# A change to a kernel

A Trainium2 kernel in Tile for eight cores. Each change is traced through the code before it is run; then its result is given, and at the end why.

## The inputs

From the reference program:

~~~python
kernel_name = 'mk_prb_d1_jaxref_r4_c1c510'
~~~

The reference program's inputs, by name, type and shape, before any split over the cores:

~~~text
L0_attn_x: bfloat16 [4, 512, 512]
L0_attn_ln1_g: bfloat16 [512]
L0_attn_ln1_b: bfloat16 [512]
L0_attn_ln2_g: bfloat16 [512]
L0_attn_ln2_b: bfloat16 [512]
L0_attn_tm_g: bfloat16 [512]
L0_attn_tm_b: bfloat16 [512]
L0_attn_time_decay: bfloat16 [512]
L0_attn_time_first: bfloat16 [512]
L0_attn_Wk: bfloat16 [512, 512]
L0_attn_Wv: bfloat16 [512, 512]
L0_attn_Wr: bfloat16 [512, 512]
L0_attn_Wo: bfloat16 [512, 512]
L0_attn_bo: bfloat16 [512]
L0_attn_cm_g: bfloat16 [512]
L0_attn_cm_b: bfloat16 [512]
L0_attn_Wck: bfloat16 [512, 2048]
L0_attn_Wcv: bfloat16 [2048, 512]
L0_attn_Wcr: bfloat16 [512, 512]
L0_ffn_Wq: bfloat16 [512, 512]
L0_ffn_Wk: bfloat16 [512, 512]
L0_ffn_Wv: bfloat16 [512, 512]
L0_ffn_Wo: bfloat16 [512, 512]
L0_ffn_w_ln1: bfloat16 [512]
L0_ffn_w_ln2: bfloat16 [512]
L0_ffn_Wr: bfloat16 [8, 512]
L0_ffn_Wg: bfloat16 [8, 1024, 512]
L0_ffn_Wu: bfloat16 [8, 1024, 512]
L0_ffn_Wd: bfloat16 [8, 512, 1024]
~~~

## The kernel

This version passes the check below.

~~~python
import numpy as np
import concourse.bass as bass
from concourse import mybir
from concourse.masks import make_identity
F32 = mybir.dt.float32
BF = mybir.dt.bfloat16
HF = mybir.dt.float16
ACT = mybir.ActivationFunctionType
OP = mybir.AluOpType
AX = mybir.AxisListType.X
GROUPS = [list(range(8))]
H = 512
CAP = 96
NJ = CAP // 16
EC = 8 * CAP
NEG = -30000.0
def input_shard_spec():
    return {"L0_attn_x": (("core_a", "core_b"), None, None)}
def kernel(tc, ins, outs):
    nc = tc.nc
    from contextlib import ExitStack
    with ExitStack() as ctx:
        _body(tc, nc, ins, outs, ctx)
def _body(tc, nc, ins, outs, ctx):
    wp = ctx.enter_context(tc.sbuf_pool(name="wp", bufs=1))
    wk = ctx.enter_context(tc.sbuf_pool(name="wk", bufs=2))
    pp = ctx.enter_context(tc.psum_pool(name="pp", bufs=1))
    def T(shape, dt, name, tag=None):
        return wp.tile(shape, dt, name=name, tag=tag or name)
    def W(shape, dt, tag, bufs=2):
        return wk.tile(shape, dt, name=tag, tag=tag, bufs=bufs)
    def PS(shape=None, dt=F32, tag="pm"):
        return pp.tile(shape or [128, 512], dt, name=tag, tag=tag, bufs=2)
    def PF(shape=None, dt=F32):
        return PS(shape, dt, "pf")
    def PA():
        return pp.tile([128, 2, 512], F32, name="pa", tag="pa", bufs=2)
    def evac(eng, out, in_, scale=None, bias=None):
        if eng == "A":
            nc.scalar.activation(
                out=out, in_=in_, func=ACT.Identity if (bias is not None) else ACT.Copy,
                scale=1.0 if scale is None else scale, **({"bias": bias} if bias is not None else {}),
            )
        elif scale is None and bias is None:
            nc.vector.tensor_copy(out=out, in_=in_)
        elif bias is None:
            nc.vector.tensor_scalar(out=out, in0=in_, scalar1=scale, scalar2=None, op0=OP.mult)
        else:
            nc.vector.tensor_scalar(out=out, in0=in_, scalar1=scale, scalar2=bias, op0=OP.mult, op1=OP.add)
    blocks = []
    def open_block():
        blocks.append(tc.block(schedule_with_timeline_sim=True))
        blocks[-1].__enter__()
    def close_block():
        blocks.pop().__exit__(None, None, None)
    ENG = [mybir.EngineType.PE, mybir.EngineType.Activation, mybir.EngineType.DVE, mybir.EngineType.Pool, mybir.EngineType.SP]
    open_block()
    x_in = ins["L0_attn_x"]
    x_t = T([128, 4, H], BF, "x_t")
    for i in range(2):
        nc.sync.dma_start(out=x_t[:, 2 * i:2 * i + 2, :], in_=x_in[0, i * 256:(i + 1) * 256, :].rearrange("(t p) f -> p t f", p=128))
    pid_v = nc.vector.partition_id()
    ev_v = nc.s_assert_within(nc.vector.snap((pid_v // 2) * 2), 0, 6)
    half_v = nc.vector.snap(pid_v % 2)
    peer_v = nc.s_assert_within(nc.vector.snap(ev_v + 1 - half_v), 0, 7)
    own_v = nc.s_assert_within(nc.vector.snap(half_v * 256), 0, 256)
    oth_v = nc.s_assert_within(nc.vector.snap((1 - half_v) * 256), 0, 256)
    own2_v = nc.s_assert_within(nc.vector.snap(half_v * 2), 0, 2)
    pid_a = nc.scalar.partition_id()
    own2_g = nc.s_assert_within(nc.gpsimd.snap((nc.gpsimd.partition_id() % 2) * 2), 0, 2)
    pid_sp = nc.sync.partition_id()
    half_sp = nc.sync.snap(pid_sp % 2)
    own_off = nc.sync.snap(half_sp * 256)
    oth_off = nc.sync.snap((1 - half_sp) * 256)
    wqkvT = T([128, 3, 4, 256], BF, "wqkvT")
    for i, n in enumerate(("Wk", "Wq", "Wv")):
        nc.sync.dma_start_transpose(out=wqkvT[:, i], in_=ins["L0_ffn_" + n][bass.ds(own_off, 256), :])
    x_own = T([128, 2, H], BF, "x_own")
    nc.sync.dma_start(out=x_own[:], in_=x_in[0, bass.ds(own_off, 256), :].rearrange("(t p) f -> p t f", p=128))
    def behind(ld, after):
        if after is not None:
            tc.add_manual_dep(ld.ins, after.ins.name, mybir.DependencyInfo(mybir.DependencyClass.Sync, mybir.DependencyReason.DATA),
                              reason="keep the DMA queues free for the exchange")
    def load_w(name, k0, nk, cols, tag, after=None):
        t = T([128, nk, cols], BF, "w_%s_%d" % (name, k0), tag)
        behind(nc.sync.dma_start(out=t[:], in_=ins[name][k0 * 128:(k0 + nk) * 128, :].rearrange("(k p) f -> p k f", p=128)), after)
        return t
    rows = np.zeros((8, 128, 4), np.float32)
    for r in range(8):
        rows[r, :, 1] = float(r % 2)
        rows[r, :, 2] = 256.0 * (1 - r % 2)
    tab = nc.inline_tensor(rows)
    percore = T([128, 4], F32, "percore")
    hflag, decb = percore[:, 1:2], percore[:, 2:3]
    warm = T([1, 1], F32, "warm")
    nc.vector.memset(warm[:], 0.0)
    nc.scalar.activation(out=warm[:], in_=warm[:], func=ACT.Exp)
    vr1 = T([4, 128], BF, "vr1")
    nc.scalar.dma_start(out=vr1[:], in_=ins["L0_ffn_w_ln1"][:].rearrange("(c p) -> c p", p=128))
    nc.scalar.dma_start(out=percore[:], in_=tab[bass.ds(pid_a, 1), :, :].rearrange("o p f -> (o p) f"))
    def bcast_load(name, after=None):
        t = T([128, H], BF, "b_" + name)
        behind(nc.sync.dma_start(out=t[:], in_=ins[name][None, :].to_broadcast([128, H])), after)
        return t
    vec_names = ["L0_ffn_w_ln2", "L0_attn_tm_g", "L0_attn_tm_b", "L0_attn_cm_g", "L0_attn_cm_b", "L0_attn_time_first", "L0_attn_time_decay"]
    vrow = T([28, 128], BF, "vrow")
    for i, n in enumerate(vec_names):
        nc.scalar.dma_start(out=vrow[4 * i:4 * i + 4, :], in_=ins[n][:].rearrange("(c p) -> c p", p=128))
    wr_n = T([8, H], BF, "wr_n")
    nc.scalar.dma_start(out=wr_n[:], in_=ins["L0_ffn_Wr"][:, :])
    ln1g, ln1b = bcast_load("L0_attn_ln1_g"), bcast_load("L0_attn_ln1_b")
    woT = T([128, 4, H], BF, "woT")
    pe_sp = bass.ds(pid_sp, 1)
    wgT = T([128, 4, 1024], BF, "wgT")
    wuT = T([128, 4, 1024], BF, "wuT")
    wdT = T([128, 8, H], BF, "wdT")
    for i, off in enumerate((own_off, oth_off)):
        nc.sync.dma_start_transpose(out=woT[:, 2 * i:2 * i + 2, :], in_=ins["L0_ffn_Wo"][:, bass.ds(off, 256)])
    nc.sync.dma_start_transpose(out=wgT[:], in_=ins["L0_ffn_Wg"][pe_sp, :, :].rearrange("o t f -> (o t) f"))
    nc.sync.dma_start_transpose(out=wuT[:], in_=ins["L0_ffn_Wu"][pe_sp, :, :].rearrange("o t f -> (o t) f"))
    nc.sync.dma_start_transpose(out=wdT[:], in_=ins["L0_ffn_Wd"][pe_sp, :, :].rearrange("o t f -> (o t) f"))
    rwv = load_w("L0_attn_Wv", 0, 4, 512, "rwv")
    rwo = load_w("L0_attn_Wo", 0, 4, 512, "rwo")
    bo_r = T([1, H], BF, "bo_r")
    nc.sync.dma_start(out=bo_r[:], in_=ins["L0_attn_bo"][None, :])
    ident = T([128, 128], BF, "ident")
    make_identity(nc, ident[:])
    mhalf = T([128, 4], F32, "mhalf")
    nc.gpsimd.memset(mhalf[:], -0.5)
    wsrc = T([128, 512], BF, "wsrc")
    nc.vector.memset(wsrc[:], 0.0)
    def order(ld, prev):
        tc.add_manual_dep(ld.ins, prev.ins.name, mybir.DependencyInfo(mybir.DependencyClass.Sync, mybir.DependencyReason.DATA),
                          reason="engine order")
    def pe_warm(n, src, pool, prev=None):
        ps = pool()
        for i in range(n):
            m = nc.tensor.matmul(ps[:, 0:512], src[:, 0:128], src[:, 0:512], start=True, stop=True)
            if prev is not None and i == 0:
                order(m, prev)
    pe_warm(13, wsrc, PF)
    def stats(src_ap, mv_ap):
        st = W([128, 6], F32, "bnst", 4)
        nc.vector.bn_stats(out=st[:], in_=src_ap)
        nc.vector.bn_aggr(out=mv_ap, in_=st[:])
    def rstd(out, var, eps, n=1):
        t = W([128, 4], F32, "rst", 4)
        nc.gpsimd.tensor_scalar(out=t[:, 0:n], in0=var, scalar1=1.0, scalar2=eps, op0=OP.mult, op1=OP.add)
        nc.gpsimd.tensor_tensor(out=out, in0=t[:, 0:n], in1=mhalf[:, 0:n], op=OP.pow)
    I32 = mybir.dt.int32
    def rstd_v(out, var, eps, n):
        x = W([128, 2], F32, "nx", 2)
        y = W([128, 2], F32, "ny", 2)
        z = W([128, 2], F32, "nz", 2)
        x, y, z = x[:, 0:n], y[:, 0:n], z[:, 0:n]
        first = nc.vector.tensor_scalar(out=x, in0=var, scalar1=1.0, scalar2=eps, op0=OP.mult, op1=OP.add)
        nc.vector.tensor_scalar(out=z.bitcast(I32), in0=x.bitcast(I32), scalar1=1, scalar2=None, op0=OP.logical_shift_right)
        nc.vector.tensor_scalar(out=y.bitcast(I32), in0=z.bitcast(I32), scalar1=-1, scalar2=0x5F3759DF, op0=OP.mult, op1=OP.add)
        for it in range(2):
            nc.vector.scalar_tensor_tensor(out=z, in0=y, scalar=-0.5, in1=x, op0=OP.mult, op1=OP.mult)
            nc.vector.tensor_tensor(out=z, in0=z, in1=y, op=OP.mult)
            nc.vector.scalar_tensor_tensor(out=out if it else y, in0=z, scalar=1.5, in1=y, op0=OP.add, op1=OP.mult)
        return first
    mv0 = T([128, 4, 5], F32, "mv0")
    ah = T([128, 4, H], BF, "ah")
    def chain(out, var, e2, n):
        t = W([128, 4], F32, "rst", 4)
        nc.gpsimd.tensor_scalar(out=t[:, 0:n], in0=var, scalar1=1.0 + e2, scalar2=e2 * 1e-5, op0=OP.mult, op1=OP.add)
        nc.gpsimd.tensor_tensor(out=out, in0=t[:, 0:n], in1=mhalf[:, 0:n], op=OP.pow)
    for t0 in (0, 2):
        for t in (t0, t0 + 1):
            stats(x_t[:, t, :], mv0[:, t, 0:2])
        chain(mv0[:, t0:t0 + 2, 4], mv0[:, t0:t0 + 2, 1], 1e-5, 2)
    for t in range(4):
        nc.vector.tensor_scalar(out=ah[:, t, :], in0=x_t[:, t, :], scalar1=mv0[:, t, 0:1], scalar2=mv0[:, t, 4:5],
                                op0=OP.subtract, op1=OP.mult)
    rstd(mv0[:, :, 2], mv0[:, :, 1], 1e-5, 4)
    chain(mv0[:, :, 3], mv0[:, :, 1], 1e-12, 4)
    mvo = T([128, 2, 5], F32, "mvo")
    nc.gpsimd.tensor_copy(out=mvo[:], in_=mv0[:, bass.ds(own2_g, 2), :])
    m01 = T([128, 128], BF, "m01")
    nc.gpsimd.memset(m01[:], 1.0)
    nc.gpsimd.affine_select(out=m01[:], in_=m01[:], compare_op=OP.is_ge, fill=0.0, base=0, pattern=[[1, 128]], channel_multiplier=-1)
    tri = T([128, 128], BF, "tri")
    nc.gpsimd.memset(tri[:], 0.0)
    nc.gpsimd.affine_select(out=tri[:], in_=tri[:], compare_op=OP.is_ge, fill=1.0, base=0, pattern=[[-1, 128]], channel_multiplier=1)
    ones = T([128, 128], BF, "ones")
    nc.gpsimd.memset(ones[:], 1.0)
    tio = T([128, 256], F32, "tio")
    nc.gpsimd.iota(tio[:], pattern=[[-1, 256]], base=255, channel_multiplier=0, allow_small_or_imprecise_dtypes=True)
    iop = T([128, CAP, 8], BF, "iop")
    nc.gpsimd.iota(iop[:], pattern=[[1, CAP], [0, 8]], base=0, channel_multiplier=0, allow_small_or_imprecise_dtypes=True)
    ident16 = T([128, 128], HF, "ident16")
    nc.gpsimd.tensor_copy(out=ident16[:], in_=ident[:])
    ps = PS([128, 4], BF)
    nc.tensor.transpose(ps[:], vr1[:], ident[0:4, 0:4])
    w1v = T([128, 4], F32, "w1v")
    nc.vector.tensor_copy(out=w1v[:], in_=ps[:])
    pe_warm(3, wsrc, PF)
    ahT = T([128, 4, H], BF, "ahT")
    for t0 in range(0, 4, 2):
        ps = PS([128, 4, 256], BF)
        for t in range(2):
            if t0 + t:
                pe_warm(1, wsrc, PF)
            for c in range(4):
                nc.tensor.transpose(ps[:, c, t * 128:(t + 1) * 128], ah[:, t0 + t, c * 128:(c + 1) * 128], ident[:])
        for c in range(4):
            evac(("VVVA" if t0 == 0 else "VAVA")[c], ahT[:, c, t0 * 128:(t0 + 2) * 128], ps[:, c, :], scale=w1v[:, c:c + 1])
    vt_ps = PF([128, 28], BF)
    nc.tensor.transpose(vt_ps[:], vrow[:], ident[0:28, 0:28])
    vec = T([128, 7, 4], F32, "vec")
    nc.vector.tensor_copy(out=vec[:].rearrange("p a b -> p (a b)"), in_=vt_ps[:])
    w2v, tmg, tmb, cmg, cmb, tfv, tdv = [vec[:, i, :] for i in range(7)]
    omtf = T([128, 4], F32, "omtf")
    nc.gpsimd.tensor_scalar(out=omtf[:], in0=tfv, scalar1=-1.0, scalar2=1.0, op0=OP.mult, op1=OP.add)
    wo_n = T([128, 4, H], BF, "wo_n", "ah")
    for i, off in enumerate((own_off, oth_off)):
        nc.sync.dma_start(out=wo_n[:, :, i * 256:(i + 1) * 256], in_=ins["L0_ffn_Wo"][:, bass.ds(off, 256)].rearrange("(r p) f -> p r f", p=128))
    kT = T([128, 2, H], BF, "kT")
    qT = T([128, 2, H], BF, "qT")
    vv = T([128, 4, 8, 33], BF, "vv")
    nc.gpsimd.memset(vv[:, :, :, 32:33], 1.0)
    def qk_proj(c, pool):
        for m, dst in ((0, kT), (1, qT)):
            ps = pool()
            for k in range(4):
                nc.tensor.matmul(ps[:], wqkvT[:, m, k, c * 128:(c + 1) * 128], ahT[:, k, :], start=k == 0, stop=k == 3)
            evac("AV"[m], dst[:, c, :], ps[:])
    def v_proj(t0):
        ps = PF([128, 2, 256])
        for t in range(2):
            for k in range(4):
                nc.tensor.matmul(ps[:, t, :], ahT[:, k, (t0 + t) * 128:(t0 + t + 1) * 128], wqkvT[:, 2, k, :], start=k == 0, stop=k == 3)
        evac("V", vv[:, t0:t0 + 2, :, 0:32], ps[:].rearrange("p t (h d) -> p t h d", d=32))
    hN = T([128, 4, 256], BF, "hN")
    scale = 32.0 ** -0.5
    mm = nc.tensor.matmul
    SK = dict(skip_group_check=True)
    rcs = T([128, 4, 4, 2, 1], F32, "rcs")
    def attn_scores(ul, kq, qq):
        pt = {}
        for kbs in ((0,), (1, 3), (2,)):
            pa = PA()
            spans = []
            o = 0
            for kb in kbs:
                spans.append((kb, o))
                o += 512 - kb * 128
            for j in range(2):
                g = 32 * (2 * ul + j)
                for n, (kb, o0) in enumerate(spans):
                    w = 512 - kb * 128
                    mm(pa[:, j, o0:o0 + w], kq(g, kb * 128, kb * 128 + 128), qq(g, kb * 128, 512), start=n == 0,
                       stop=n == len(spans) - 1, **SK)
            p = W([128, 2, o], BF, "p%d" % kbs[0], 2)
            nc.scalar.activation(out=p[:], in_=pa[:, :, 0:o], func=ACT.Exp, scale=scale)
            for kb, o0 in spans:
                pt[kb] = (p, o0)
                nc.vector.tensor_tensor(out=p[:, :, o0:o0 + 128], in0=p[:, :, o0:o0 + 128],
                                        in1=m01[:].unsqueeze(1).to_broadcast([128, 2, 128]), op=OP.mult)
        return pt
    def attn_av(pt, vh, rc, hn):
        ou = PS([128, 4, 2, 33])
        first = True
        for j in range(2):
            for qt in range(4):
                for kb in range(qt + 1):
                    p, o0 = pt[kb]
                    a = o0 + (qt - kb) * 128
                    mm(ou[:, qt, j, :], p[:, j, a:a + 128], vh(kb, j), start=first, stop=kb == qt, **SK)
                    first = False
        nc.vector.reciprocal(out=rc, in_=ou[:, :, :, 32:33])
        nc.vector.tensor_tensor(out=hn.rearrange("p q (h d) -> p q h d", d=32),
                                in0=ou[:, :, :, 0:32], in1=rc.to_broadcast([128, 4, 2, 32]), op=OP.mult)
    def scores(u):
        c = u // 2
        return attn_scores(u % 2, lambda g, a, b: kT[g:g + 32, c, a:b], lambda g, a, b: qT[g:g + 32, c, a:b])
    def av(u, pt):
        attn_av(pt, lambda kb, j: vv[:, kb, 2 * u + j, :], rcs[:, u], hN[:, :, u * 64:(u + 1) * 64])
    kq_dram = nc.dram_tensor("kq_scratch", [2, 256, H], BF)
    hT = T([128, 4, 256], BF, "hT")
    hpay = T([128, 512], BF, "hpay")
    def heads_out():
        pss = [PS([128, H], BF) for _ in range(2)]
        for c in range(2):
            for t in range(4):
                nc.tensor.transpose(pss[c][:, t * 128:(t + 1) * 128], hN[:, t, c * 128:(c + 1) * 128], ident[:])
        for c in range(2):
            nc.vector.tensor_copy(out=hpay[:, c * 256:(c + 1) * 256], in_=pss[c][:, bass.ds(oth_v, 256)])
        for c in range(2):
            nc.vector.tensor_copy(out=hT[:, c, :], in_=pss[c][:, bass.ds(own_v, 256)])
    def exact_attention():
        maskw = T([128, 896], BF, "maskw")
        nc.gpsimd.memset(maskw[:], 0.0)
        nc.gpsimd.affine_select(out=maskw[:], in_=maskw[:], compare_op=OP.is_ge, fill=NEG, base=384, pattern=[[-1, 896]], channel_multiplier=1)
        for m, src in ((0, kT), (1, qT)):
            nc.sync.dma_start(out=kq_dram[m].rearrange("(c p) t -> p c t", p=128), in_=src[:])
        with tc.For_i(0, 8) as h:
            kqh = W([32, 2, H], BF, "p0", 2)
            nc.sync.dma_start(out=kqh[:], in_=kq_dram[:, bass.ds(h * 32, 32), :].rearrange("m p t -> p m t"))
            vh = W([128, 4, 32], BF, "tm", 2)
            nc.vector.tensor_copy(out=vh[:], in_=vv[:, :, bass.ds(h, 1), 0:32].rearrange("p k o d -> p k (o d)"))
            with tc.For_i(0, 4) as qt:
                qh = W([32, 128], BF, "aff", 2)
                nc.vector.tensor_copy(out=qh[:], in_=kqh[:, 1, bass.ds(qt * 128, 128)])
                ps = PF()
                mm(ps[:], qh[:], kqh[:, 0, :], start=True, stop=True)
                sc = W([128, H], F32, "p1", 2)
                nc.vector.tensor_tensor(out=sc[:], in0=ps[:], in1=maskw[:, bass.ds(384 - qt * 128, 512)], op=OP.add)
                st = W([128, 4], F32, "rst", 4)
                nc.vector.tensor_reduce(out=st[:, 0:1], in_=sc[:], axis=AX, op=OP.max)
                nc.vector.tensor_scalar(out=st[:, 1:2], in0=st[:, 0:1], scalar1=-scale, scalar2=None, op0=OP.mult)
                pr = W([128, H], BF, "p2", 2)
                nc.scalar.activation(out=pr[:], in_=sc[:], func=ACT.Exp, scale=scale, bias=st[:, 1:2], accum_out=st[:, 2:3])
                nc.vector.reciprocal(out=st[:, 3:4], in_=st[:, 2:3])
                ps = PF([128, H], BF)
                for kb in range(4):
                    nc.tensor.transpose(ps[:, kb * 128:(kb + 1) * 128], pr[:, kb * 128:(kb + 1) * 128], ident[:])
                prT = W([128, H], BF, "p2", 2)
                nc.vector.tensor_copy(out=prT[:], in_=ps[:])
                ps = PS([128, 32])
                for kb in range(4):
                    mm(ps[:], prT[:, kb * 128:(kb + 1) * 128], vh[:, kb, :], start=kb == 0, stop=kb == 3)
                nc.vector.tensor_scalar(out=hN[:, bass.ds(qt, 1), bass.ds(h * 32, 32)].rearrange("p o d -> p (o d)"), in0=ps[:],
                                        scalar1=st[:, 3:4], scalar2=None, op0=OP.mult)
    qk_proj(0, PS)
    pts = [scores(0)]
    v_proj(0)
    v_proj(2)
    qk_proj(1, PF)
    for u in range(1, 4):
        pts.append(scores(u))
        av(u - 1, pts[u - 1])
    av(3, pts[3])
    okc = T([128, 32], F32, "okc")
    okd = T([128, 32], F32, "okd")
    cnt = T([128, 1], F32, "cnt")
    cntb = T([128, 1], BF, "cntb")
    flag = T([1, 1], mybir.dt.int32, "flag")
    rcf = rcs[:].rearrange("p a b c d -> p (a b c d)")
    nc.vector.tensor_scalar(out=okc[:], in0=rcf, scalar1=1e-30, scalar2=None, op0=OP.is_ge)
    nc.vector.scalar_tensor_tensor(out=okd[:], in0=rcf, scalar=1e30, in1=okc[:], op0=OP.is_le, op1=OP.mult, accum_out=cnt[:])
    nc.vector.tensor_copy(out=cntb[:], in_=cnt[:])
    ps = PS([1, 1])
    nc.tensor.matmul(ps[:], cntb[:], ones[:, 0:1], start=True, stop=True)
    nc.vector.tensor_copy(out=flag[:], in_=ps[:])
    heads_out()
    wrT = T([128, 4, 8], HF, "wrT")
    ps = PF([128, 4, 8], BF)
    for k in range(4):
        nc.tensor.transpose(ps[:, k, :], wr_n[:, k * 128:(k + 1) * 128], ident[0:8, 0:8])
    for k in range(4):
        evac("V", wrT[:, k, :], ps[:, k, :], scale=w2v[:, k:k + 1])
    def affine_ln(src, mean, rs, g, b, dst):
        t = W([128, H], HF, "aff", 2)
        nc.gpsimd.tensor_scalar(out=t[:], in0=src, scalar1=mean, scalar2=rs, op0=OP.subtract, op1=OP.mult)
        nc.vector.tensor_tensor(out=t[:], in0=t[:], in1=g[:], op=OP.mult)
        nc.vector.tensor_tensor(out=t[:], in0=t[:], in1=b[:], op=OP.add)
        mv = W([128, 2], F32, "affmv", 2)
        stats(t[:], mv[:])
        rr = W([128, 1], F32, "affr", 2)
        rstd(rr[:], mv[:, 1:2], 1e-12)
        nc.vector.tensor_scalar(out=dst, in0=t[:], scalar1=mv[:, 0:1], scalar2=rr[:], op0=OP.subtract, op1=OP.mult)
    def to_chan(src, dst, g, b, engs):
        for c in range(4):
            ps = PF([128, 256], HF)
            for t in range(2):
                nc.tensor.transpose(ps[:, t * 128:(t + 1) * 128], src[:, t, c * 128:(c + 1) * 128], ident16[:])
            evac(engs[c], dst[:, c, 1:257], ps[:], scale=g[:, c:c + 1], bias=b[:, c:c + 1])
    xlh = T([128, 2, H], HF, "xlh")
    for t in range(2):
        affine_ln(x_own[:, t, :], mvo[:, t, 0:1], mvo[:, t, 3:4], ln1g, ln1b, xlh[:, t, :])
    xn = T([128, 2, H], HF, "xn")
    for t in range(2):
        nc.gpsimd.tensor_scalar(out=xn[:, t, :], in0=x_own[:, t, :], scalar1=mvo[:, t, 0:1], scalar2=mvo[:, t, 2:3],
                                op0=OP.subtract, op1=OP.mult)
    xlT = T([128, 4, 257], HF, "xlT")
    to_chan(xlh, xlT, tmg, tmb, "VVVV")
    okv = nc.values_load(flag[0:1, 0:1], engines=ENG, min_val=0, max_val=4096)
    close_block()
    with tc.If(okv < 4096, preferred_fallthrough_block=False):
        exact_attention()
        heads_out()
    open_block()
    hrec = T([128, 8, 512], BF, "hrec")
    with tc.collective(replica_groups=GROUPS, shared_outs=[hrec[:]], sems=1, stream="moe") as cc:
        inc = cc.remote_dma_broadcast_einops(hrec[:], hpay[:],
                                             remote_sem=cc.sems[0], repeat="R p f -> S p R f")
        cc.wait_inc(cc.sems[0], inc, acquire=[hrec[:]])
    w2h = T([128, 4, 8], HF, "w2h")
    ps = PF([128, 4, 8])
    for c in range(4):
        for k in range(4):
            nc.tensor.matmul(ps[:, c, :], wo_n[:, k, c * 128:(c + 1) * 128], wrT[:, k, :], start=k == 0, stop=k == 3)
    nc.vector.tensor_copy(out=w2h[:], in_=ps[:])
    xnT = T([128, 4, 256], HF, "xnT")
    for c0 in range(0, 4, 2):
        ps = PF([128, 2, 256], HF)
        for c in range(2):
            for t in range(2):
                nc.tensor.transpose(ps[:, c, t * 128:(t + 1) * 128], xn[:, t, (c0 + c) * 128:(c0 + c + 1) * 128], ident16[:])
        evac("V", xnT[:, c0:c0 + 2, :], ps[:])
    decbias = T([128, 4], F32, "decbias")
    nc.vector.tensor_scalar(out=decbias[:], in0=tdv, scalar1=decb, scalar2=None, op0=OP.mult)
    dec = T([128, 4, 256], HF, "dec")
    for c in range(4):
        nc.scalar.activation(out=dec[:, c, :], in_=tio[:], func=ACT.Exp, scale=tdv[:, c:c + 1], bias=decbias[:, c:c + 1])
    pay1 = T([128, 8], F32, "pay1")
    def rwv_proj(c, prev=None):
        ps = PF([128, 256])
        for k in range(4):
            m = nc.tensor.matmul(ps[:], rwv[:, k, c * 128:(c + 1) * 128], xlT[:, k, 1:257], start=k == 0, stop=k == 3)
            if prev is not None and k == 0:
                order(m, prev)
        jk = W([128, 256], F32, "jk", 1)
        nc.vector.scalar_tensor_tensor(out=jk[:], in0=ps[:], scalar=1.0, in1=dec[:, c, :], op0=OP.mult, op1=OP.mult,
                                       accum_out=pay1[:, c:c + 1])
    rwv_proj(0)
    rwv_proj(1)
    mixT = T([128, 4, 256], HF, "mixT")
    for c in range(4):
        tm = W([128, 256], HF, "tm", 2)
        nc.vector.tensor_scalar(out=tm[:, 1:256], in0=xlT[:, c, 1:256], scalar1=omtf[:, c:c + 1], scalar2=None, op0=OP.mult)
        nc.vector.scalar_tensor_tensor(out=mixT[:, c, 1:256], in0=xlT[:, c, 2:257], scalar=tfv[:, c:c + 1], in1=tm[:, 1:256], op0=OP.mult, op1=OP.add)
    h_arrived = nc.vector.tensor_copy(out=hT[:, 2:4, :], in_=hrec[:, bass.ds(peer_v, 1), :].rearrange("p o (c t) -> p (o c) t", c=2))
    ssq = T([128, 2], F32, "ssq")
    r2 = T([128, 2], F32, "r2")
    xr = T([128, 2, H], BF, "xr")
    lg = PF([128, 2, 8])
    for t in range(2):
        for k in range(4):
            nc.tensor.matmul(lg[:, t, :], xnT[:, k, t * 128:(t + 1) * 128], wrT[:, k, :], start=t + k == 0, stop=False, **SK)
    for k in range(4):
        for t in range(2):
            nc.tensor.matmul(lg[:, t, :], hT[:, k, t * 128:(t + 1) * 128], w2h[:, k, :], start=False, stop=k == 3, **SK)
    lgs = T([128, 2, 8], F32, "lgs")
    nc.vector.tensor_copy(out=lgs[:], in_=lg[:])
    xps = []
    for t in range(2):
        ps = PS()
        xps.append(ps)
        nc.tensor.matmul(ps[:], ident16[:], xn[:, t, :], start=True, stop=False)
        for k in range(4):
            nc.tensor.matmul(ps[:], hT[:, k, t * 128:(t + 1) * 128], woT[:, k, :], start=False, stop=k == 3)
        junk = W([128, H], BF, "p2", 2)
        nc.scalar.activation(out=junk[:], in_=ps[:], func=ACT.Square, accum_out=ssq[:, t:t + 1])
    t2s = T([128, 2], F32, "t2s")
    nc.gpsimd.tensor_scalar(out=t2s[:], in0=ssq[:], scalar1=1.0 / H, scalar2=1e-5, op0=OP.mult, op1=OP.add)
    nc.gpsimd.tensor_tensor(out=r2[:], in0=t2s[:], in1=mhalf[:, 0:2], op=OP.pow)
    for t in range(2):
        evac("VA"[t], xr[:, t, :], xps[t][:], scale=r2[:, t:t + 1])
    top = T([128, 2, 8], F32, "top")
    for t in range(2):
        nc.vector.max(out=top[:, t, :], in_=lgs[:, t, :])
    mask = T([128, 2, 8], BF, "mask")
    cw = T([128, 2, 8], F32, "cw")
    ntop = T([128, 2], F32, "ntop")
    den = T([128, 2], F32, "den")
    nc.vector.tensor_tensor(out=mask[:], in0=lgs[:], in1=top[:, :, 1:2].to_broadcast([128, 2, 8]), op=OP.is_ge)
    posp = PF([128, 2, 8])
    nc.tensor.matmul(posp[:, 0, :], tri[:], mask[:, 0, :], start=True, stop=True)
    nc.tensor.matmul(posp[:, 1, :], tri[:], mask[:, 1, :], start=True, stop=False)
    pos_last = nc.tensor.matmul(posp[:, 1, :], ones[:], mask[:, 0, :], start=False, stop=True)
    posm = T([128, 2, 8], F32, "posm")
    nc.vector.tensor_scalar(out=posm[:], in0=mask[:], scalar1=-1000.0, scalar2=1000.0, op0=OP.mult, op1=OP.add)
    nc.vector.tensor_tensor(out=posm[:], in0=posm[:], in1=posp[:], op=OP.add)
    posb = T([128, 2, 8], BF, "posb")
    nc.vector.tensor_copy(out=posb[:], in_=posm[:])
    dsp = T([128, 2, CAP, 8], BF, "dsp")
    for t in range(2):
        dsp_last = nc.vector.tensor_tensor(out=dsp[:, t], in0=iop[:], in1=posb[:, t, :].unsqueeze(1).to_broadcast([128, CAP, 8]), op=OP.is_equal)
    rwv_proj(2, pos_last)
    rwv_proj(3, pos_last)
    nc.vector.tensor_copy(out=pay1[:, 4:8], in_=xlT[:, :, 256])
    rec1 = T([128, 8, 8], F32, "rec1")
    with tc.collective(replica_groups=GROUPS, shared_outs=[rec1[:]], sems=1, stream="rwkv") as cc:
        inc = cc.remote_dma_broadcast_einops(rec1[:], pay1[:], remote_sem=cc.sems[0], repeat="R p f -> S p R f")
        cc.wait_inc(cc.sems[0], inc, acquire=[rec1[:]])
    pair1 = T([128, 2, 8], F32, "pair1")
    p1_arrived = nc.vector.tensor_copy(out=pair1[:], in_=rec1[:, bass.ds(ev_v, 2), :])
    rwr = load_w("L0_attn_Wr", 0, 4, 512, "rwr", p1_arrived)
    pe_warm(6, junk, lambda: PA()[:, 0, :], pos_last)
    xs = T([128, 8, 4, CAP], BF, "xs")
    xe = T([128, 8, 4, CAP], BF, "xe")
    hc = CAP // 2
    for k in range(4):
        pa = PA() if k < 2 else None
        for s in range(2):
            ps = pa[:, s, 0:8 * hc] if k < 2 else (PF if k == 2 else PS)([128, 8 * hc])[:]
            for t in range(2):
                dis_last = nc.tensor.matmul(ps, xr[:, t, k * 128:(k + 1) * 128], dsp[:, t, s * hc:(s + 1) * hc, :], start=t == 0, stop=t == 1)
            evac("VA"[(k + s) % 2], xs[:, :, k, s * hc:(s + 1) * hc], ps.rearrange("p (i e) -> p e i", e=8), scale=w2v[:, k:k + 1])
    with tc.collective(replica_groups=GROUPS, shared_outs=[xe[:]], sems=1, stream="moe") as cc:
        inc = cc.remote_dma_broadcast_einops(xe[:].rearrange("p s k i -> p s (k i)"), xs[:].rearrange("p s k i -> p s (k i)"),
                                             remote_sem=cc.sems[0], rearrange="R p S f -> S p R f")
        cc.wait_inc(cc.sems[0], inc, acquire=[xe[:]])
    ovf = T([128, 2, 8], F32, "ovf")
    ocn = T([128, 1], F32, "ocn")
    ocb = T([128, 1], BF, "ocb")
    oflag = T([1, 1], mybir.dt.int32, "oflag")
    nc.vector.tensor_scalar(out=ovf[:], in0=posm[:], scalar1=CAP - 0.5, scalar2=None, op0=OP.is_ge)
    nc.vector.scalar_tensor_tensor(out=ovf[:], in0=posm[:], scalar=500.0, in1=ovf[:], op0=OP.is_le, op1=OP.mult, accum_out=ocn[:])
    nc.vector.tensor_copy(out=ocb[:], in_=ocn[:])
    ps = PS([1, 1])
    ov_last = nc.tensor.matmul(ps[:], ocb[:], ones[:, 0:1], start=True, stop=True)
    nc.vector.tensor_copy(out=oflag[:], in_=ps[:])
    vmx = T([128, 4], F32, "vmx")
    nc.vector.tensor_tensor(out=vmx[:], in0=pair1[:, 0, 0:4], in1=pair1[:, 1, 0:4], op=OP.add)
    vmb = T([128, 4, 128], BF, "vmb")
    nc.vector.tensor_copy(out=vmb[:], in_=vmx[:].unsqueeze(2).to_broadcast([128, 4, 128]))
    nc.vector.tensor_scalar(out=xlT[:, :, 0], in0=pair1[:, 0, 4:8], scalar1=hflag, scalar2=None, op0=OP.mult)
    tm0 = T([128, 4], F32, "tm0")
    tm1 = T([128, 4], F32, "tm1")
    nc.vector.tensor_tensor(out=tm0[:], in0=xlT[:, :, 0], in1=omtf[:], op=OP.mult)
    nc.vector.tensor_tensor(out=tm1[:], in0=xlT[:, :, 1], in1=tfv, op=OP.mult)
    nc.vector.tensor_tensor(out=mixT[:, :, 0], in0=tm0[:], in1=tm1[:], op=OP.add)
    ups = PF()
    for k in range(4):
        m = nc.tensor.matmul(ups[:], vmb[:, k, :], rwo[:, k, :], start=k == 0, stop=False)
        if k == 0:
            order(m, dis_last)
    nc.tensor.matmul(ups[:], ones[0:1, :], bo_r[:], start=False, stop=True)
    uh = T([128, H], HF, "uh")
    evac("A", uh[:], ups[:], scale=0.5)
    x2 = T([128, 2, H], HF, "x2")
    xch = T([128, 2, H], HF, "xch", "kT")
    mvx = T([128, 2, 2], F32, "mvx")
    mvy = T([128, 2, 2], F32, "mvy")
    rsx = T([128, 2], F32, "rsx")
    rsy = T([128, 2], F32, "rsy")
    affx = T([128, 2, H], HF, "affx", "xlh2")
    for t in range(2):
        ps = PF()
        for k in range(4):
            nc.tensor.matmul(ps[:], mixT[:, k, t * 128:(t + 1) * 128], rwr[:, k, :], start=k == 0, stop=k == 3)
        th = W([128, H], BF, "th", 2)
        nc.scalar.activation(out=th[:], in_=ps[:], func=ACT.Tanh, scale=0.5)
        tmp = W([128, H], HF, "tmpx", 2)
        nc.vector.scalar_tensor_tensor(out=tmp[:], in0=th[:], scalar=1.0, in1=uh[:], op0=OP.add, op1=OP.mult)
        nc.vector.tensor_tensor(out=x2[:, t, :], in0=tmp[:], in1=xn[:, t, :], op=OP.add)
        stats(x2[:, t, :], mvx[:, t, :])
    base = T([128, 2, H], F32, "base")
    for t in range(2):
        order(nc.vector.tensor_tensor(out=base[:, t, :], in0=xps[t][:], in1=x_own[:, t, :], op=OP.add), dsp_last)
    nc.vector.scalar_tensor_tensor(out=ntop[:], in0=top[:, :, 0], scalar=-1.0, in1=r2[:], op0=OP.mult, op1=OP.mult)
    for t in range(2):
        nc.scalar.activation(out=cw[:, t, :], in_=lgs[:, t, :], func=ACT.Exp, scale=r2[:, t:t + 1], bias=ntop[:, t:t + 1])
    nc.vector.tensor_tensor(out=cw[:], in0=cw[:], in1=mask[:], op=OP.mult)
    nc.vector.tensor_reduce(out=den[:], in_=cw[:], axis=AX, op=OP.add)
    nc.vector.reciprocal(out=den[:], in_=den[:])
    nc.vector.tensor_tensor(out=cw[:], in0=cw[:], in1=den[:].unsqueeze(2).to_broadcast([128, 2, 8]), op=OP.mult)
    nc.vector.tensor_tensor(out=ovf[:], in0=ovf[:], in1=cw[:], op=OP.mult)
    ov = nc.values_load(oflag[0:1, 0:1], engines=ENG, min_val=0, max_val=4096)
    close_block()
    with tc.If(ov > 0, preferred_fallthrough_block=False):
        xrT = T([128, 4, 256], BF, "xrT", "qT")
        for c0 in range(0, 4, 2):
            ps = PS([128, 2, 256], BF)
            for c in range(2):
                for t in range(2):
                    nc.tensor.transpose(ps[:, c, t * 128:(t + 1) * 128], xr[:, t, (c0 + c) * 128:(c0 + c + 1) * 128], ident[:])
            evac("V", xrT[:, c0:c0 + 2, :], ps[:])
        wgf, wuf = ins["L0_ffn_Wg"], ins["L0_ffn_Wu"]
        with tc.For_i(0, 8) as e:
            with tc.For_i(0, 8) as ic:
                gu = W([128, 2, H], BF, "p0", 2)
                dn = W([128, 4, 128], BF, "p2", 2)
                nc.sync.dma_start(out=gu[:, 0, :], in_=wgf[bass.ds(e, 1), bass.ds(ic * 128, 128), :].rearrange("o p f -> p (o f)"))
                nc.sync.dma_start(out=gu[:, 1, :], in_=wuf[bass.ds(e, 1), bass.ds(ic * 128, 128), :].rearrange("o p f -> p (o f)"))
                nc.sync.dma_start(out=dn[:], in_=ins["L0_ffn_Wd"][bass.ds(e, 1), :, bass.ds(ic * 128, 128)].rearrange("o (t p) f -> p (o t) f", p=128))
                ps = PF([128, 4, 256], BF)
                for k in range(4):
                    for m in range(2):
                        nc.tensor.transpose(ps[:, k, m * 128:(m + 1) * 128], gu[:, m, k * 128:(k + 1) * 128], ident[:])
                guT = W([128, 4, 256], BF, "p1", 2)
                for k in range(4):
                    evac("V", guT[:, k, :], ps[:, k, :], scale=w2v[:, k:k + 1])
                ps = PF([128, H], BF)
                for k in range(4):
                    nc.tensor.transpose(ps[:, k * 128:(k + 1) * 128], dn[:, k, :], ident[:])
                dnT = W([128, H], BF, "th", 2)
                evac("V", dnT[:], ps[:])
                for t in range(2):
                    ps = PS([128, 256])
                    for k in range(4):
                        nc.tensor.matmul(ps[:], xrT[:, k, t * 128:(t + 1) * 128], guT[:, k, :], start=k == 0, stop=k == 3)
                    sg = W([128, 128], BF, "aff", 2)
                    nc.scalar.activation(out=sg[:], in_=ps[:, 0:128], func=ACT.Silu)
                    av = W([128, 128], BF, "tm", 2)
                    nc.vector.tensor_tensor(out=av[:], in0=ps[:, 128:256], in1=sg[:], op=OP.mult)
                    ps = PF([128, 128], BF)
                    nc.tensor.transpose(ps[:], av[:], ident[:])
                    aT = W([128, 128], BF, "fin", 4)
                    evac("V", aT[:], ps[:])
                    ps = PS()
                    nc.tensor.matmul(ps[:], aT[:], dnT[:], start=True, stop=True)
                    nc.vector.scalar_tensor_tensor(out=base[:, t, :], in0=ps[:], scalar=ovf[:, t, bass.ds(e, 1)], in1=base[:, t, :], op0=OP.mult, op1=OP.add)
    open_block()
    xe_arrived = nc.gpsimd.tensor_copy(out=warm[:], in_=xe[0:1, 0, 0, 0:1])
    ln2g, ln2b = bcast_load("L0_attn_ln2_g", xe_arrived), bcast_load("L0_attn_ln2_b", xe_arrived)
    wck = [load_w("L0_attn_Wck", 0, 2, 2048, "wck0", xe_arrived)]
    wck.append(load_w("L0_attn_Wck", 2, 2, 2048, "wck1", xe_arrived))
    wcr = load_w("L0_attn_Wcr", 0, 4, 512, "wcr", xe_arrived)
    wcv = [load_w("L0_attn_Wcv", 4 * i, 4, 512, ("wcv0", "wcv1", "ahT", "ah")[i], xe_arrived) for i in range(4)]
    actT = [T([128, 4, EC], BF, "actT0", "wqkvT"), T([128, 4, EC], BF, "actT1")]
    HN = EC // 2
    def expert_up(it):
        hg = PA()
        hu = PA()
        for (dst, w) in ((hg, wgT), (hu, wuT)):
            for k in range(4):
                for s in range(2):
                    up = nc.tensor.matmul(dst[:, s, 0:HN], w[:, k, it * 128:(it + 1) * 128], xe[:, :, k, :].rearrange("p r (j i) -> p j r i", i=16)[:, s * (NJ // 2):(s + 1) * (NJ // 2)],
                                     start=k == 0, stop=k == 3)
        sg = W([128, 2, HN], BF, "p1", 2)
        nc.scalar.activation(out=sg[:], in_=hg[:, :, 0:HN], func=ACT.Silu)
        return up, nc.vector.tensor_tensor(out=actT[it // 4][:, it % 4, :].rearrange("p (s n) -> p s n", s=2), in0=hu[:, :, 0:HN], in1=sg[:], op=OP.mult)
    def aff2(t, prev):
        a = affx[:, t, :]
        order(nc.vector.tensor_scalar(out=a, in0=x2[:, t, :], scalar1=mvx[:, t, 0:1], scalar2=rsx[:, t:t + 1], op0=OP.subtract, op1=OP.mult), prev)
        nc.vector.tensor_tensor(out=a, in0=a, in1=ln2g[:], op=OP.mult)
        nc.vector.tensor_tensor(out=a, in0=a, in1=ln2b[:], op=OP.add)
        stats(a, mvy[:, t, :])
    e0 = expert_up(0)
    e1 = expert_up(1)
    order(rstd_v(rsx[:], mvx[:, :, 1], 1e-12, 2), e1[1])
    e2 = expert_up(2)
    aff2(0, e2[1])
    e3 = expert_up(3)
    aff2(1, e3[1])
    e4 = expert_up(4)
    order(rstd_v(rsy[:], mvy[:, :, 1], 1e-12, 2), e4[1])
    for t in range(2):
        nc.vector.tensor_scalar(out=xch[:, t, :], in0=affx[:, t, :], scalar1=mvy[:, t, 0:1], scalar2=rsy[:, t:t + 1], op0=OP.subtract, op1=OP.mult)
        nc.gpsimd.tensor_tensor(out=base[:, t, :], in0=base[:, t, :], in1=x2[:, t, :], op=OP.add)
    xcT = T([128, 4, 257], HF, "xcT")
    to_chan(xch, xcT, cmg, cmb, "VAVA")
    pay2 = T([128, 4], HF, "pay2")
    nc.vector.tensor_copy(out=pay2[:], in_=xcT[:, :, 256])
    rec2 = T([128, 8, 4], HF, "rec2")
    with tc.collective(replica_groups=GROUPS, shared_outs=[rec2[:]], sems=1, stream="rwkv") as cc:
        inc = cc.remote_dma_broadcast_einops(rec2[:], pay2[:], remote_sem=cc.sems[0], repeat="R p f -> S p R f")
        cc.wait_inc(cc.sems[0], inc, acquire=[rec2[:]])
    nc.vector.tensor_scalar(out=xcT[:, :, 0], in0=rec2[:, bass.ds(ev_v, 1), :].rearrange("p o f -> p (o f)"),
                            scalar1=hflag, scalar2=None, op0=OP.mult)
    e5 = expert_up(5)
    e6 = expert_up(6)
    e7 = expert_up(7)
    cwT = T([128, 2, NJ, 128], BF, "cwT")
    for t in range(2):
        dw = W([128, NJ, 8, 16], BF, "dw", 1)
        dwi = nc.vector.tensor_tensor(out=dw[:].rearrange("p j e i -> p j i e"), in0=dsp[:, t].rearrange("p (j i) e -> p j i e", i=16),
                                in1=cw[:, t, :].unsqueeze(1).unsqueeze(1).to_broadcast([128, NJ, 16, 8]), op=OP.mult)
        order(dwi, e7[1])
        ps = PF([128, NJ, 128], BF)
        for j in range(NJ):
            nc.tensor.transpose(ps[:, j, :], dw[:, j].rearrange("p e i -> p (e i)"), ident[:])
        evac("V", cwT[:, t], ps[:])
    out = outs[0]
    yr = []
    ys = T([128, 2, NJ, 256], BF, "ys", "xs")
    for n in range(2):
        y = T([128, NJ, 256], BF, "yr%d" % n)
        for j in range(NJ):
            ps = PS([128, 256])
            for it in range(8):
                nc.tensor.matmul(ps[:], actT[it // 4][:, it % 4, j * 128:(j + 1) * 128], wdT[:, it, n * 256:(n + 1) * 256], start=it == 0, stop=it == 7)
            evac("A" if j % 2 else "V", ys[:, n, j, :], ps[:])
        with tc.collective(replica_groups=GROUPS, shared_outs=[y[:]], sems=1, stream="moe") as cc:
            inc = cc.remote_dma_broadcast_einops(y[:].rearrange("p j f -> p (j f)"), ys[:, n].rearrange("p j f -> p (j f)"),
                                                 remote_sem=cc.sems[0], rearrange="R (S i) f -> S (R i) f")
            cc.wait_inc(cc.sems[0], inc, acquire=[y[:]])
        yr.append(y)
    kcT = T([128, 16, 256], BF, "kcT", "hrec")
    for f0 in range(0, 16, 2):
        ps = PF([128, 2, 256])
        for f in range(2):
            for k in range(4):
                nc.tensor.matmul(ps[:, f, :], wck[k // 2][:, k % 2, (f0 + f) * 128:(f0 + f + 1) * 128], xcT[:, k, 0:256],
                                 start=k == 0, stop=k == 3)
        kr = W([128, 2, 256], BF, "kr", 2)
        nc.scalar.activation(out=kr[:], in_=ps[:], func=ACT.Relu)
        nc.vector.tensor_tensor(out=kcT[:, f0:f0 + 2, :], in0=kr[:], in1=kr[:], op=OP.mult)
    for n in range(2):
        for t in range(2):
            fs = slice(n * 256, (n + 1) * 256)
            ps = PF([128, 2, 256])
            for k in range(4):
                nc.tensor.matmul(ps[:, 0, :], xcT[:, k, 1 + t * 128:129 + t * 128], wcr[:, k, fs], start=k == 0, stop=k == 3)
            th = W([128, 256], BF, "th2", 2)
            nc.scalar.activation(out=th[:], in_=ps[:, 0, :], func=ACT.Tanh, scale=0.5)
            for f in range(16):
                vc_last = nc.tensor.matmul(ps[:, 1, :], kcT[:, f, t * 128:(t + 1) * 128], wcv[f // 4][:, f % 4, fs], start=f == 0, stop=f == 15)
            rv = W([128, 256], F32, "p0", 2)
            nc.vector.scalar_tensor_tensor(out=rv[:], in0=th[:], scalar=1.0, in1=ps[:, 1, :], op0=OP.add, op1=OP.mult)
            nc.vector.scalar_tensor_tensor(out=base[:, t, fs], in0=rv[:], scalar=0.5, in1=base[:, t, fs], op0=OP.mult, op1=OP.add)
            pn = 2 * t + n
            ps = PS([128, 256])
            for j in range(NJ):
                m = nc.tensor.matmul(ps[:], cwT[:, t, j, :], yr[n][:, j, :], start=j == 0, stop=j == NJ - 1)
                if j == 0:
                    order(m, vc_last)
            fin = W([128, 256], BF, "fin", 4)
            nc.vector.tensor_tensor(out=fin[:], in0=ps[:], in1=base[:, t, fs], op=OP.add)
            every = T([128, 8, 256], BF, "every%d" % pn, ("woT", "x_t", "rwv", "woT")[pn])
            with tc.collective(replica_groups=GROUPS, shared_outs=[every[:]], sems=1, stream="moe") as cc:
                inc = cc.remote_dma_broadcast_einops(every[:], fin[:], remote_sem=cc.sems[0], repeat="R p f -> S p R f")
                cc.wait_inc(cc.sems[0], inc, acquire=[every[:]])
            for b in range(4):
                nc.sync.dma_start(out=out[b, :, fs].rearrange("(r t p) f -> t p r f", t=2, p=128)[t], in_=every[:, 2 * b:2 * b + 2, :])
    close_block()
~~~

## The check

Each version is built for the chip and then run in the instruction-level simulator with its race detector on. The run must end, and the outputs must be finite and agree with the reference within bounds. A version can fail by a data race, a semaphore race, a deadlock, NaN or inf, wrong values, a read of memory that it has not written, or a refusal by the build. The simulator fills memory that was never written with NaN and refuses most reads of bytes that still belong to an earlier tile. Tile gives a tile its slot at its first write; tiles of one tag take their slots in the order in which the code first writes them, while other ready work may be reordered; a deadlock over slots is found when the kernel is built.

## Change 1, to the kernel above

~~~diff
--- before.py
+++ after.py
@@ -37,16 +37,15 @@
         return pp.tile([128, 2, 512], F32, name="pa", tag="pa", bufs=2)
     def evac(eng, out, in_, scale=None, bias=None):
         if eng == "A":
-            nc.scalar.activation(
+            return nc.scalar.activation(
                 out=out, in_=in_, func=ACT.Identity if (bias is not None) else ACT.Copy,
                 scale=1.0 if scale is None else scale, **({"bias": bias} if bias is not None else {}),
             )
-        elif scale is None and bias is None:
-            nc.vector.tensor_copy(out=out, in_=in_)
-        elif bias is None:
-            nc.vector.tensor_scalar(out=out, in0=in_, scalar1=scale, scalar2=None, op0=OP.mult)
-        else:
-            nc.vector.tensor_scalar(out=out, in0=in_, scalar1=scale, scalar2=bias, op0=OP.mult, op1=OP.add)
+        if scale is None and bias is None:
+            return nc.vector.tensor_copy(out=out, in_=in_)
+        if bias is None:
+            return nc.vector.tensor_scalar(out=out, in0=in_, scalar1=scale, scalar2=None, op0=OP.mult)
+        return nc.vector.tensor_scalar(out=out, in0=in_, scalar1=scale, scalar2=bias, op0=OP.mult, op1=OP.add)
     blocks = []
     def open_block():
         blocks.append(tc.block(schedule_with_timeline_sim=True))
@@ -407,15 +406,17 @@
     for c in range(4):
         nc.scalar.activation(out=dec[:, c, :], in_=tio[:], func=ACT.Exp, scale=tdv[:, c:c + 1], bias=decbias[:, c:c + 1])
     pay1 = T([128, 8], F32, "pay1")
-    def rwv_proj(c, prev=None):
+    def rwv_proj(c, prev=None, vprev=None):
         ps = PF([128, 256])
         for k in range(4):
             m = nc.tensor.matmul(ps[:], rwv[:, k, c * 128:(c + 1) * 128], xlT[:, k, 1:257], start=k == 0, stop=k == 3)
             if prev is not None and k == 0:
                 order(m, prev)
         jk = W([128, 256], F32, "jk", 1)
-        nc.vector.scalar_tensor_tensor(out=jk[:], in0=ps[:], scalar=1.0, in1=dec[:, c, :], op0=OP.mult, op1=OP.mult,
+        j = nc.vector.scalar_tensor_tensor(out=jk[:], in0=ps[:], scalar=1.0, in1=dec[:, c, :], op0=OP.mult, op1=OP.mult,
                                        accum_out=pay1[:, c:c + 1])
+        if vprev is not None:
+            order(j, vprev)
     rwv_proj(0)
     rwv_proj(1)
     mixT = T([128, 4, 256], HF, "mixT")
@@ -424,6 +425,7 @@
         nc.vector.tensor_scalar(out=tm[:, 1:256], in0=xlT[:, c, 1:256], scalar1=omtf[:, c:c + 1], scalar2=None, op0=OP.mult)
         nc.vector.scalar_tensor_tensor(out=mixT[:, c, 1:256], in0=xlT[:, c, 2:257], scalar=tfv[:, c:c + 1], in1=tm[:, 1:256], op0=OP.mult, op1=OP.add)
     h_arrived = nc.vector.tensor_copy(out=hT[:, 2:4, :], in_=hrec[:, bass.ds(peer_v, 1), :].rearrange("p o (c t) -> p (o c) t", c=2))
+    rwr = load_w("L0_attn_Wr", 0, 4, 512, "rwr", h_arrived)
     ssq = T([128, 2], F32, "ssq")
     r2 = T([128, 2], F32, "r2")
     xr = T([128, 2, H], BF, "xr")
@@ -449,7 +451,8 @@
     nc.gpsimd.tensor_scalar(out=t2s[:], in0=ssq[:], scalar1=1.0 / H, scalar2=1e-5, op0=OP.mult, op1=OP.add)
     nc.gpsimd.tensor_tensor(out=r2[:], in0=t2s[:], in1=mhalf[:, 0:2], op=OP.pow)
     for t in range(2):
-        evac("VA"[t], xr[:, t, :], xps[t][:], scale=r2[:, t:t + 1])
+        xr_evac = evac("AV"[t], xr[:, t, :], xps[t][:], scale=r2[:, t:t + 1])
+    base = T([128, 2, H], F32, "base")
     top = T([128, 2, 8], F32, "top")
     for t in range(2):
         nc.vector.max(out=top[:, t, :], in_=lgs[:, t, :])
@@ -470,8 +473,8 @@
     dsp = T([128, 2, CAP, 8], BF, "dsp")
     for t in range(2):
         dsp_last = nc.vector.tensor_tensor(out=dsp[:, t], in0=iop[:], in1=posb[:, t, :].unsqueeze(1).to_broadcast([128, CAP, 8]), op=OP.is_equal)
-    rwv_proj(2, pos_last)
-    rwv_proj(3, pos_last)
+    rwv_proj(2, pos_last, xr_evac)
+    rwv_proj(3, pos_last, xr_evac)
     nc.vector.tensor_copy(out=pay1[:, 4:8], in_=xlT[:, :, 256])
     rec1 = T([128, 8, 8], F32, "rec1")
     with tc.collective(replica_groups=GROUPS, shared_outs=[rec1[:]], sems=1, stream="rwkv") as cc:
@@ -479,8 +482,9 @@
         cc.wait_inc(cc.sems[0], inc, acquire=[rec1[:]])
     pair1 = T([128, 2, 8], F32, "pair1")
     p1_arrived = nc.vector.tensor_copy(out=pair1[:], in_=rec1[:, bass.ds(ev_v, 2), :])
-    rwr = load_w("L0_attn_Wr", 0, 4, 512, "rwr", p1_arrived)
     pe_warm(6, junk, lambda: PA()[:, 0, :], pos_last)
+    for t in range(2):
+        evac("A", base[:, t, :], xps[t][:])
     xs = T([128, 8, 4, CAP], BF, "xs")
     xe = T([128, 8, 4, CAP], BF, "xe")
     hc = CAP // 2
@@ -490,7 +494,7 @@
             ps = pa[:, s, 0:8 * hc] if k < 2 else (PF if k == 2 else PS)([128, 8 * hc])[:]
             for t in range(2):
                 dis_last = nc.tensor.matmul(ps, xr[:, t, k * 128:(k + 1) * 128], dsp[:, t, s * hc:(s + 1) * hc, :], start=t == 0, stop=t == 1)
-            evac("VA"[(k + s) % 2], xs[:, :, k, s * hc:(s + 1) * hc], ps.rearrange("p (i e) -> p e i", e=8), scale=w2v[:, k:k + 1])
+            xs_evac = evac("VA"[(k + s) % 2], xs[:, :, k, s * hc:(s + 1) * hc], ps.rearrange("p (i e) -> p e i", e=8), scale=w2v[:, k:k + 1])
     with tc.collective(replica_groups=GROUPS, shared_outs=[xe[:]], sems=1, stream="moe") as cc:
         inc = cc.remote_dma_broadcast_einops(xe[:].rearrange("p s k i -> p s (k i)"), xs[:].rearrange("p s k i -> p s (k i)"),
                                              remote_sem=cc.sems[0], rearrange="R p S f -> S p R f")
@@ -540,9 +544,8 @@
         nc.vector.scalar_tensor_tensor(out=tmp[:], in0=th[:], scalar=1.0, in1=uh[:], op0=OP.add, op1=OP.mult)
         nc.vector.tensor_tensor(out=x2[:, t, :], in0=tmp[:], in1=xn[:, t, :], op=OP.add)
         stats(x2[:, t, :], mvx[:, t, :])
-    base = T([128, 2, H], F32, "base")
-    for t in range(2):
-        order(nc.vector.tensor_tensor(out=base[:, t, :], in0=xps[t][:], in1=x_own[:, t, :], op=OP.add), dsp_last)
+    for t in range(2):
+        nc.gpsimd.tensor_tensor(out=base[:, t, :], in0=base[:, t, :], in1=x_own[:, t, :], op=OP.add)
     nc.vector.scalar_tensor_tensor(out=ntop[:], in0=top[:, :, 0], scalar=-1.0, in1=r2[:], op0=OP.mult, op1=OP.mult)
     for t in range(2):
         nc.scalar.activation(out=cw[:, t, :], in_=lgs[:, t, :], func=ACT.Exp, scale=r2[:, t:t + 1], bias=ntop[:, t:t + 1])
@@ -647,6 +650,20 @@
     e5 = expert_up(5)
     e6 = expert_up(6)
     e7 = expert_up(7)
+    th2 = []
+    def rc_proj(n):
+        ps = PF([128, 2, 256])
+        for t in range(2):
+            for k in range(4):
+                m = nc.tensor.matmul(ps[:, t, :], xcT[:, k, 1 + t * 128:129 + t * 128], wcr[:, k, n * 256:(n + 1) * 256], start=k == 0, stop=k == 3)
+                if t + k == 0:
+                    first = m
+        th = W([128, 2, 256], BF, "th2", 2)
+        nc.scalar.activation(out=th[:], in_=ps[:], func=ACT.Tanh, scale=0.5)
+        th2.append(th)
+        return first, m
+    rc0 = rc_proj(0)
+    order(rc0[0], e7[0])
     cwT = T([128, 2, NJ, 128], BF, "cwT")
     for t in range(2):
         dw = W([128, NJ, 8, 16], BF, "dw", 1)
@@ -662,11 +679,14 @@
     ys = T([128, 2, NJ, 256], BF, "ys", "xs")
     for n in range(2):
         y = T([128, NJ, 256], BF, "yr%d" % n)
-        for j in range(NJ):
-            ps = PS([128, 256])
-            for it in range(8):
-                nc.tensor.matmul(ps[:], actT[it // 4][:, it % 4, j * 128:(j + 1) * 128], wdT[:, it, n * 256:(n + 1) * 256], start=it == 0, stop=it == 7)
-            evac("A" if j % 2 else "V", ys[:, n, j, :], ps[:])
+        for j0 in range(0, NJ, 2):
+            ps = PA()
+            for j in range(2):
+                for it in range(8):
+                    m = nc.tensor.matmul(ps[:, j, 0:256], actT[it // 4][:, it % 4, (j0 + j) * 128:(j0 + j + 1) * 128], wdT[:, it, n * 256:(n + 1) * 256], start=it == 0, stop=it == 7)
+                    if n + j0 + j + it == 0:
+                        order(m, rc0[1])
+            evac("A", ys[:, n, j0:j0 + 2, :], ps[:, :, 0:256])
         with tc.collective(replica_groups=GROUPS, shared_outs=[y[:]], sems=1, stream="moe") as cc:
             inc = cc.remote_dma_broadcast_einops(y[:].rearrange("p j f -> p (j f)"), ys[:, n].rearrange("p j f -> p (j f)"),
                                                  remote_sem=cc.sems[0], rearrange="R (S i) f -> S (R i) f")
@@ -682,18 +702,17 @@
         kr = W([128, 2, 256], BF, "kr", 2)
         nc.scalar.activation(out=kr[:], in_=ps[:], func=ACT.Relu)
         nc.vector.tensor_tensor(out=kcT[:, f0:f0 + 2, :], in0=kr[:], in1=kr[:], op=OP.mult)
+    rc1 = rc_proj(1)
     for n in range(2):
         for t in range(2):
             fs = slice(n * 256, (n + 1) * 256)
-            ps = PF([128, 2, 256])
-            for k in range(4):
-                nc.tensor.matmul(ps[:, 0, :], xcT[:, k, 1 + t * 128:129 + t * 128], wcr[:, k, fs], start=k == 0, stop=k == 3)
-            th = W([128, 256], BF, "th2", 2)
-            nc.scalar.activation(out=th[:], in_=ps[:, 0, :], func=ACT.Tanh, scale=0.5)
+            ps = PF([128, 256])
             for f in range(16):
-                vc_last = nc.tensor.matmul(ps[:, 1, :], kcT[:, f, t * 128:(t + 1) * 128], wcv[f // 4][:, f % 4, fs], start=f == 0, stop=f == 15)
+                vc_last = nc.tensor.matmul(ps[:], kcT[:, f, t * 128:(t + 1) * 128], wcv[f // 4][:, f % 4, fs], start=f == 0, stop=f == 15)
+                if n + t + f == 0:
+                    order(vc_last, rc1[1])
             rv = W([128, 256], F32, "p0", 2)
-            nc.vector.scalar_tensor_tensor(out=rv[:], in0=th[:], scalar=1.0, in1=ps[:, 1, :], op0=OP.add, op1=OP.mult)
+            nc.vector.scalar_tensor_tensor(out=rv[:], in0=th2[n][:, t, :], scalar=1.0, in1=ps[:], op0=OP.add, op1=OP.mult)
             nc.vector.scalar_tensor_tensor(out=base[:, t, fs], in0=rv[:], scalar=0.5, in1=base[:, t, fs], op0=OP.mult, op1=OP.add)
             pn = 2 * t + n
             ps = PS([128, 256])
~~~

### Trace

1. Hunks in order.
   - `evac` returns its instruction.
   - `rwv_proj` gains `vprev`, an edge into the DVE op that writes `jk` and `pay1`.
   - The `rwr` load is gated by `h_arrived`, not `p1_arrived`.
   - The xr evacuations swap engines ("AV"), and `base` is declared earlier.
   - ACT copies `xps` into `base` before dispatch. GpSimd adds `x_own` later, and the old DVE add with its `dsp_last` edge goes.
   - `xs_evac` is an unused name.
   - `rc_proj(n)` does both t in one `pf` bank, with tag `th2` now [128,2,256] BF. Edges are e7[0] → rc0 → first y matmul.
   - The y projection moves from `pm` to pairs in `pa`, all evacuated by ACT.
   - The final loop uses `PF([128,256])`, `th2[n][:, t, :]` and an edge from rc1.

2. `evac`. Branch A returns the activation. Otherwise (None, None) gives the copy, no bias gives one-op `tensor_scalar`, and a bias gives the two-op form. Each earlier `return` replaces an `elif`, so no call runs two branches. The emitted instructions are unchanged.

3. Can `order(j, vprev)` close a cycle? `xr_evac` ends as the t=1 instruction, `"AV"[1]` = V, so both ends are on DVE. It needs `r2`, which needs `t2s`, `ssq` and the two Square activations on `xps`. None of these reads `jk`, `pay1` or the `pf` tiles of `rwv_proj(2)` or `(3)`. The `pf` sequence is lg, posp, rwv2, rwv3. lg is freed by the `lgs` copy and posp by the `posm` add, neither of which waits on rwv. `jk` has one slot: rwv3's write waits for rwv2's release, which only needs `xr_evac`. The graph stays acyclic.

4. `rwr`. The tag is its own, with one tile, and it is written once before `mixT @ rwr`. The DMA on SP now waits for `h_arrived`, which reads `hrec` after `cc.wait_inc`. Could a later DMA queued on SP be held until a peer acts, closing a ring over cores? `h_arrived` needs the `hpay` sends, and those precede it in the program on every core and do not depend on `rwr`. The rwkv send of `pay1` is not an input of `h_arrived`. No ring follows. The removed `p1_arrived` edge guarded no data: `pair1` and `rwr` share no bytes.

5. `xps` and `pm` slots. xps[0] and xps[1] fill both `pm` slots. Readers are Square (ACT), the xr evacuation (ACT for t=0, DVE for t=1) and the new `evac("A", base[:, t, :], xps[t][:])`. The next `pm` tiles are the two at k==3, `PS([128, 8*hc])`, 384 fp32 = 1536 B. Their first write waits for the ACT base copies. Do those copies wait on dispatch? Their inputs are `xps` and the fresh `base` tile only, and the k<3 tiles are in `pa` and `pf`. No loop. For t=1 ACT and DVE read one bank, and the Trainium skill's PSUM page says simultaneous reads by two engines collide. The dependency tracking serializes any two engines on one bank of a tensor, so the pair is ordered.

6. `base` values. ACT writes fp32 `xps`. GpSimd then does `base + x_own` in place, both operands in SBUF, so the no-PSUM rule is met. A bf16 second input beside fp32 is of the same kind as the kept `base + x2` (fp16) add on that engine. Elementwise in place, each element is read before its own write. The sum equals the old one. The first reader after it is the `ov` branch or the GpSimd add of `x2`, both later in program order on the same tile, so the RAW edge exists. `x_own` has its own tag and is still alive.

7. `rc_proj(0)` indices. t=0 reads columns 1:129 and t=1 reads 129:257. xcT has 257 columns, all filled 1:257 by `to_chan`. Column 0, from `rec2`, is not read. `wcr[:, k, 0:256]` and `[:, k, 256:512]` match the old `fs`. Does t=1's `start=True` damage t=0? It clears bits over the 2 KiB bank, not data, and t=0's group ended at k=3. Its sums stay readable, and no later matmul adds to them.

8. `th2` slots. There are two tiles (rc0, rc1) for two buffers. rc0 is last read at n=0, t=1, and rc1 takes the other slot, so neither waits on the other. `th2[n][:, t, :]` is [128,256], matching `ps[:]`. The value is tanh(0.5·x) for the same n, t as before.

9. SBUF sum, as `th2` grows by 1024 B. In `wp` the large tags add to 179840 (for instance wgT, wuT and wdT 24576, wck 16384, xs and xe 12288, hrec 8192, actT0 and actT1 12288) and the small ones, padded to 32 B, to 2912: 182752. In `wk`, p0 4096, p1 4096, p2 2048, tm 1024, aff 2048, th 2048, tmpx 2048, jk 1024, dw 1536, kr 2048, th2 2048, fin 2048, small 576: 26688. Together 209440, against about 208 KiB. It fits, with about 3,400 B left.

10. Edges on PE: the last e7 up matmul → rc0 first, and rc0 last → y matmul (n=0, j0=0, j=0, it=0). rc0 needs `wcr` (a load behind `xe_arrived`), `xcT` and a `pf` slot. The `pf` order is to_chan's four, rc0, cwT t=0, cwT t=1, eight kc, rc1, then four finals. rc0 is freed by Tanh. cwT t=1 waits at most for that and for `dw`, which waits for e7[1]. Nothing there waits on y.

11. y in `pa`. The tile is [128,2,512] fp32, so j=0 and j=1 lie in separate banks and each start clears only its own. Trips: j0=0 writes chunks 0 and 1, j0=2 chunks 2 and 3, j0=4 chunks 4 and 5. With NJ=6 all are covered, the last lhsT being columns 640:768 of EC=768. Evacuation is [128,2,256] to `ys[:, n, j0:j0+2, :]`, equal shapes. The e7 `hg` and `hu` tiles are freed by Silu and the multiply, independent of y. `pa` has no later user. PSUM stays 2+2+4 = 8 banks.

12. Final loop. rc1's matmuls precede the vc group in code, with the edge at f=0, n=t=0. rc1 reads no result of that loop. `ps` of `pf` is read by the `rv` op, then freed, and the `pm` tile carries the combine. `vc_last` at f=15 is still what `order(m, vc_last)` uses. The alternation over two `pf` slots proceeds.

13. Forecast: no fault was found. The riskiest new access is ACT's read of `xps` into `base` before the `pm` slots are reused. It is closed by its placement before `for k in range(4)`, and by inputs that need nothing from dispatch. Some risk remains in the tight SBUF total and in scheduler effects that are not printed. The version is expected to pass.

Verdict before the run: it passes the check (chance of passing: 88 in 100).

### Result

The version passed the check.

## Why change 1 passed

A near version deadlocked:

~~~text
concourse.bass_interp.DeadlockException: Deadlock detected!
Tile pm_872 (needed by I-873, InstMatmult from kernel.py::493) is waiting for a slot of tag 'pm' (without tag= or offset=, a tile's tag is its name) of pool 'pp' (bufs=2); all of that tag's slots are held by pm_777, pm_785.
If the tiles on a line above must be live at the same time, raise bufs= for their tag or give some of them another tag.
Core 0, ins I-874, InstMatmult from kernel.py::493 deadlocked waiting for instruction I-873, InstMatmult from kernel.py::493 to start in instruction I-874
[cut]
~~~

From that version to this one:

~~~diff
--- before.py
+++ after.py
@@ -453,4 +453,5 @@
     for t in range(2):
         xr_evac = evac("AV"[t], xr[:, t, :], xps[t][:], scale=r2[:, t:t + 1])
+    base = T([128, 2, H], F32, "base")
     top = T([128, 2, 8], F32, "top")
     for t in range(2):
@@ -483,4 +484,6 @@
     p1_arrived = nc.vector.tensor_copy(out=pair1[:], in_=rec1[:, bass.ds(ev_v, 2), :])
     pe_warm(6, junk, lambda: PA()[:, 0, :], pos_last)
+    for t in range(2):
+        evac("A", base[:, t, :], xps[t][:])
     xs = T([128, 8, 4, CAP], BF, "xs")
     xe = T([128, 8, 4, CAP], BF, "xe")
@@ -542,7 +545,6 @@
         nc.vector.tensor_tensor(out=x2[:, t, :], in0=tmp[:], in1=xn[:, t, :], op=OP.add)
         stats(x2[:, t, :], mvx[:, t, :])
-    base = T([128, 2, H], F32, "base")
-    for t in range(2):
-        order(nc.vector.tensor_tensor(out=base[:, t, :], in0=xps[t][:], in1=x_own[:, t, :], op=OP.add), xs_evac)
+    for t in range(2):
+        nc.gpsimd.tensor_tensor(out=base[:, t, :], in0=base[:, t, :], in1=x_own[:, t, :], op=OP.add)
     nc.vector.scalar_tensor_tensor(out=ntop[:], in0=top[:, :, 0], scalar=-1.0, in1=r2[:], op0=OP.mult, op1=OP.mult)
     for t in range(2):
~~~

The most breakable place is the `pm` tag, with two slots. Both are held by `xps[0]` and `xps[1]` until their last readers finish. At k=3 the dispatch loop calls `PS([128, 8 * hc])` for s=0 and again for s=1, so it needs a slot back.

The line that keeps this right is `evac("A", base[:, t, :], xps[t][:])`. It reads `xps`, writes `base` and, like the other readers of `xps`, needs nothing from dispatch, so the slots come free without any dispatch result. The later `nc.gpsimd.tensor_tensor` on `base` and `x_own` reads SBUF only and holds no `pm` slot.

The near version still read `xps[t][:]` in a DVE add ordered behind `xs_evac`, the last evacuation of the k=3 tiles. That evacuation needs the k=3 matmuls, these need a slot, and the slots wait for the add. The message states the slot part: `pm_872`, needed by I-873, waits while `pm_777` and `pm_785` hold both slots. Line 493 of the near version is the dispatch matmul, by the line numbers of the diff. The holders are the two `xps` tiles, the last two of tag `pm` written before the k=3 tiles.

The rule comes from the message and the checker's terms: a tile takes its slot at its first write, and a slot held by a live tile is not given out. Ordering edges that put the release of all of a full tag's slots behind the tag's next tile are a deadlock.

The trace in hindsight. The forecast was right. Step 5 decided it, with the cause the near run confirms.

Three steps overstate. Step 3: "which only needs `xr_evac`" is false; rwv2's DVE op also needs its four matmuls, the first ordered after `pos_last`, and `dec`. Step 10: "waits at most for that and for `dw`, which waits for e7[1]" is false; `dw` has one buffer, so its t=1 write also waits for the t=0 transposes. Neither omission closes a cycle. Step 13 credits the placement before `for k in range(4)`; the kernel at the top passes with its last read of `xps` written after that loop, behind `dsp_last`. What closes the risk is that the read needs nothing from the k=3 tiles.

Step 9 recounts to 182752 + 26688 = 209440 B, leaving about 3,400. The pass settles its space doubt and step 13's scheduler doubt; chip behaviour is not run.

To carry over. When an ordering edge is added to, or moved on, the last reader of a PSUM tile, list the next tiles of its tag and check that the edge's source does not need one of them. With both slots held, the last reader of at least one of them must be able to finish first.
